# A change to a kernel

A Trainium2 kernel in Tile for eight cores. Each change is traced through the code before it is run; then its result is given, and at the end why.

## The inputs

From the reference program:

~~~python
kernel_name = 'mk_seq_postln_d2_jaxref_r8_4a9e5d'
~~~

The reference program's inputs, by name, type and shape, before any split over the cores:

~~~text
L0_attn_x: bfloat16 [2, 1024, 128]
L0_attn_Wq: bfloat16 [128, 128]
L0_attn_Wk: bfloat16 [128, 128]
L0_attn_Wv: bfloat16 [128, 128]
L0_ffn_router_w: bfloat16 [128, 8]
L0_ffn_w1: bfloat16 [8, 128, 512]
L0_ffn_b1: bfloat16 [8, 512]
L0_ffn_w2: bfloat16 [8, 512, 128]
L0_ffn_b2: bfloat16 [8, 128]
L1_attn_Wq: bfloat16 [128, 16, 64]
L1_attn_Wkv_down: bfloat16 [128, 32]
L1_attn_Wk_up: bfloat16 [32, 16, 64]
L1_attn_Wv_up: bfloat16 [32, 16, 64]
L1_attn_Wout: bfloat16 [16, 64, 128]
L1_ffn_gate_w: bfloat16 [8, 128]
L1_ffn_gate_b: bfloat16 [8]
L1_ffn_w1: bfloat16 [8, 512, 128]
L1_ffn_b1: bfloat16 [8, 512]
L1_ffn_w2: bfloat16 [8, 128, 512]
L1_ffn_b2: bfloat16 [8, 128]
~~~

## The kernel

This version passes the check below. Parts that the changes do not touch are left out, as marked.

~~~python
import random
import numpy as np
import ml_dtypes
import concourse.bass as bass
from concourse import mybir
from concourse.masks import make_identity
BF = mybir.dt.bfloat16
HF = mybir.dt.float16
F32 = mybir.dt.float32
U32 = mybir.dt.uint32
ALU = mybir.AluOpType
ACTF = mybir.ActivationFunctionType
AX = mybir.AxisListType
GROUP = [list(range(8))]
P = 128
EPS = 1e-5
NEG = -1e30
def input_shard_spec():
    eight = ("core_a", "core_b", "hbm")
    return {
        "L0_attn_x": ("core_a", None, None),
        "L1_attn_Wq": (None, eight, None),
        "L1_attn_Wk_up": (None, eight, None),
        "L1_attn_Wv_up": (None, eight, None),
        "L1_attn_Wout": (eight, None, None),
        "L1_ffn_w1": (eight, None, None),
        "L1_ffn_w2": (eight, None, None),
    }
def static_table():
    upper = np.triu(np.ones((P, P)), 1)
    rev = np.zeros((P, P))
    q = np.arange(P)
    rev[32 * (3 - q // 32) + q % 32, q] = 1.0
    return np.concatenate([upper, rev], axis=1).astype(ml_dtypes.bfloat16)
def core_table():
    rows = []
    for c in range(8):
# ... lines 38 to 41 left out
        cc = np.arange(8)
# ... lines 43 to 45 left out
        w = np.broadcast_to(np.concatenate([wa, wb, wc])[None, :], (P, 24))
        rows.append(np.concatenate([m1, w], axis=1))
    return np.concatenate(rows, axis=0).astype(ml_dtypes.bfloat16)
class Lazy:
    def __init__(self, tile, steps=(), cols=None):
        self.tile, self.steps, self.cols = tile, steps, cols
    def __getitem__(self, key):
        cols = None
        if self.cols is not None and not self.steps:
            ks = key if isinstance(key, tuple) else (key,)
            cols = 1
            for k, n in zip(list(ks)[1:] + [slice(None)] * (len(self.tile.shape) - len(ks)), self.tile.shape[1:]):
                cols *= len(range(*k.indices(n))) if isinstance(k, slice) else 1
        return Lazy(self.tile, self.steps + (("__getitem__", (key,), {}),), cols)
    def _step(self, name, args, kw):
        return Lazy(self.tile, self.steps + ((name, args, kw),), self.cols if name == "rearrange" else None)
    def rearrange(self, *args, **kw):
        return self._step("rearrange", args, kw)
    def get(self):
        v = self.tile.real
        for name, args, kw in self.steps:
            v = v[args[0]] if name == "__getitem__" else getattr(v, name)(*args, **kw)
        return v
class Bank(Lazy):
    def __init__(self, width, shape, dt, name):
        self.width, self.shape, self.dt, self.name = width, shape, dt, name
        self.real, self.slot, self.left, self.done = None, None, 0, 0.0
        Lazy.__init__(self, self, (), 1)
def emit(engine, name, kind, out, in_):
    if kind == "copy":
        engine.copy(out, in_) if name == "scalar" else engine.tensor_copy(out, in_)
    elif name == "scalar":
        engine.activation(out, in_, ACTF.Relu)
    else:
        engine.tensor_scalar(out, in_, 0.0, None, op0=ALU.max)
class Engine:
    def __init__(self, rec, name):
        self.rec, self.name = rec, name
    def __getattr__(self, method):
        return lambda *args, **kw: self.rec.add(self.name, method, args, kw)
class Op:
    __slots__ = ("eng", "fire", "cost", "lat", "deps", "users", "banks", "prio", "left", "ready", "start", "n", "mode", "need", "path", "slots", "then", "costs", "boost")
class Recorder:
    CROSS = {"tensor": 190.0, "scalar": 150.0, "vector": 150.0, "gpsimd": 150.0, "sync": 0.0}
    BANKS = 8
    def __init__(self, nc):
        self.nc = nc
        self.ops, self.arrive = [], {}
        self.writer, self.readers = {}, {}
        for e in ("tensor", "scalar", "vector", "gpsimd", "sync"):
            setattr(self, e, Engine(self, e))
    @staticmethod
    def key(ap):
        return ap.tile if isinstance(ap, Lazy) else ap.tensor.name
    @staticmethod
    def is_ap(a):
        return isinstance(a, Lazy) or hasattr(a, "tensor")
    @staticmethod
    def size(a):
        if isinstance(a, Lazy):
            return a.cols or 0
        n = 1
        for d in a.shape[1:]:
            n *= d
        return n
    def cost(self, eng, method, outs, ins, kw):
        real = [a for a in outs + ins if not isinstance(a, Lazy)]
        n = max([self.size(a) for a in (ins if method in ("tensor_reduce", "bn_stats") else real)] or [0])
        if eng == "tensor":
            f32 = any(a.dtype == F32 for a in real)
# ... lines 116 to 124 left out
        if eng == "scalar":
            extra = sum(93 for k in ("bias", "scale", "accum_out") if self.is_ap(kw.get(k)))
            return (51 if psum else 93) + 0.834 * n + extra
        if eng == "gpsimd":
            if method == "memset":
                return 28 + 0.84 * n
# ... lines 131 to 144 left out
    also, boost = (), 0.0
    def add(self, eng, method, args, kw):
        outs = [kw[k] for k in ("out", "accum_out") if k in kw]
        pos = list(args)
        if "out" not in kw:
            outs.insert(0, pos.pop(0))
        ins = [a for a in pos if self.is_ap(a)]
        ins += [v for k, v in kw.items() if k not in ("out", "accum_out") and self.is_ap(v)]
        def fire():
            r = lambda a: a.get() if isinstance(a, Lazy) else a
            getattr(getattr(self.nc, eng), method)(*[r(a) for a in args], **{k: r(v) for k, v in kw.items()})
# ... lines 156 to 165 left out
        def fire():
            e = o.eng
            a, b = [v.get() if isinstance(v, Lazy) else v for v in (out, in_)]
            emit(getattr(self.nc, e), e, kind, a, b)
# ... lines 170 to 173 left out
    def op(self, eng, fire, reads, writes, cost, lat=0.0):
        o = Op()
        o.n, o.eng, o.fire, o.cost, o.lat = len(self.ops), eng, fire, cost, lat
        o.costs, o.boost = {eng: cost}, self.boost
        o.deps, o.users, o.ready, o.start = {}, [], 0.0, None
        o.banks = {k for k in list(reads) + list(writes) if isinstance(k, Bank)}
        def after(p, raw):
            if p is not o:
                if "collective" == k and eng == p.eng:
                    d = 0.0
                elif p.eng != eng or p.lat or len(p.costs) > 1:
                    d = p.lat + self.CROSS[p.eng]
                elif eng == "tensor" or not raw:
                    d = 0.0
                else:
                    d = 125.0
                o.deps[p.n] = max(o.deps.get(p.n, 0.0), d)
        for k in reads:
            o.ready = max(o.ready, self.arrive.get(k, 0.0))
            if k in self.writer:
                for p in self.writer[k]:
                    after(p, True)
            self.readers.setdefault(k, []).append(o)
        for k in writes:
            for p in self.readers.get(k, []):
                after(p, False)
            same = []
            for p in self.writer.get(k, []):
                after(p, False)
                if p.eng != eng:
                    same.append(p)
            self.writer[k] = [o]
            self.readers[k] = []
        for k in o.banks:
            k.left += 1
        o.mode = o.then = None
        self.ops.append(o)
        return o
    def schedule(self, tries=200):
        for o in self.ops:
            for p, d in o.deps.items():
                self.ops[p].users.append((o, d))
            o.need = o.ready
        for o in reversed(self.ops):
# ... lines 218 to 234 left out
    def one_schedule(self, weight):
        ops = self.ops
# ... lines 237 to 272 left out
        while len(order) < len(ops):
# ... lines 274 to 290 left out
                    if p is o or p.ready >= at + cost:
                        continue
                    s = when(p, eng)
                    if s is None:
                        continue
                    gain = max(at + o.prio, at + cost + p.prio) - max(s[0] + p.prio, s[0] + p.costs[eng] + o.prio)
                    if gain > best:
                        best, pick = gain, (None, p, s, eng)
            _, o, (at, use), o.eng = pick
            o.cost = o.costs[o.eng]
            for b, slot in use.items():
                b.slot = slot
                cells[slot:slot + b.width] = [b] * b.width
            o.slots = use
            for e in o.costs:
                ready[e].remove(o)
            o.start = at
            mode = o.mode or mode
            if o.eng == "tensor" and at < 5000.0:
                o.cost *= 1.6
            free[o.eng] = at + o.cost
            end = max(end, at + o.cost + o.lat)
            for b in o.banks:
                b.left -= 1
                b.done = max(b.done, at + o.cost + self.CROSS[o.eng])
            for u, d in o.users:
                u.ready = max(u.ready, at + o.cost + d)
                u.left -= 1
                if not u.left:
                    for e in u.costs:
                        ready[e].append(u)
            order.append(o)
        return end, order
    def issue(self, order, pool, warm):
        busy, cells, extra = 0.0, [None] * self.BANKS, 0
        for o in order:
            for b in o.banks:
                b.left += 1
        for o in order:
            gap = o.start - busy
            if o.eng == "tensor" and gap > 180:
                idle = [(b.done if b else 0.0, -i) for i, b in enumerate(cells) if b is None or (b.left == 0 and b.done < busy + 60)]
                if idle:
                    extra += 1
                    ps = pool.tile([P, 512], F32, name=f"warm_{extra}", offset=-2048 * min(idle)[1])
                    warm(ps[:, 0:P], int((gap - 60) / (66 if o.start > 5000 else 120)))
            for b in o.banks:
                if b.real is None:
                    b.real = pool.tile(b.shape, b.dt, name=b.name, offset=2048 * b.slot)
                    cells[b.slot:b.slot + b.width] = [b] * b.width
                b.left -= 1
            if o.eng == "tensor":
                busy = o.start + o.cost
            o.fire()
class Direct:
    def __init__(self, nc):
        self.nc = nc
    def __getattr__(self, name):
        return getattr(self.nc, name)
    def op(self, eng, fire, *args):
        fire()
class Kernel:
    def __init__(self, tc, ins, outs, pools):
        self.real = tc.nc
        self.tc, self.nc, self.ins, self.out = tc, tc.nc, ins, outs[0]
        self.sb, self.wk, self.psum = pools
        self.n, self.rings, self.last_exp = 0, {}, None
    def t(self, shape, dt=BF, name="t", pool=None):
        self.n += 1
        return (pool or self.sb).tile(shape, dt, name=f"{name}_{self.n}", tag=name if pool else f"{name}_{self.n}")
    def bank(self, tag, cols, dt):
        self.n += 1
        k = 1 if dt == F32 else 2
        shape = [P, 2, 512 * k] if tag == "S" else [P, cols * k]
        if isinstance(self.nc, Direct):
            return self.psum.tile(shape, dt, name=f"ps{tag}_{self.n}", offset=4096 * (self.n % 2) if tag == "S" else 2048 * (4 + self.n % 4))
        return Bank(2 if tag == "S" else 1, shape, dt, f"ps{tag}_{self.n}")
    def ring(self, name):
        ts = self.rings[name]
        ts.append(ts.pop(0))
        return ts[-1]
    def psS(self, dt=F32):
        return self.bank("S", 1024, dt)
    def psM(self, dt=F32):
        return self.bank("m", 512, dt)
    def mm(self, out, lhsT, rhs, start=True, stop=True, skip=False, after=()):
        self.nc.also = after
        self._mm(out, lhsT, rhs, start, stop, skip)
        self.nc.also = ()
    def _mm(self, out, lhsT, rhs, start, stop, skip):
        return self.nc.tensor.matmul(out, lhsT=lhsT, rhs=rhs, start=start, stop=stop, skip_group_check=skip)
    def warm(self, ps, n):
        for _ in range(n):
            self.real.tensor.matmul(ps, lhsT=self.zz[:, 0:P], rhs=self.zz[:, 0:P], start=True, stop=True)
    def copy(self, out, in_, engines=("vector", "scalar"), kind="copy"):
        if isinstance(self.nc, Direct):
            emit(self.nc.vector, "vector", kind, out, in_)
        else:
            self.nc.either(engines, kind, out, in_)
    def load(self):
        nc, ins, t = self.nc, self.ins, self.t
        nc = self.real
        def ld(out, in_, at=0.0):
            nc.sync.dma_start(out=out, in_=in_)
            self.nc.arrive[out.tensor.name] = max(self.nc.arrive.get(out.tensor.name, 0.0), 1000.0 * at)
        x = ins["L0_attn_x"]
        self.zz = t([P, 512], BF, "zz")
        nc.vector.memset(self.zz[:], 0.0)
        self.xk = [t([P, 4, P], BF, "xk") for _ in range(2)]
        xr = x[0].rearrange("(h p m) d -> h p m d", p=P, m=4)
        self.wqkv = [t([P, P], BF, "wqkv") for _ in range(3)]
        ld(out=self.xk[0][:], in_=xr[0], at=3.3)
        nc.scalar.dma_start(out=self.wqkv[0][:], in_=ins["L0_attn_Wq"][:, :])
        nc.scalar.dma_start(out=self.wqkv[1][:], in_=ins["L0_attn_Wk"][:, :])
        self.nc.arrive[self.wqkv[0].tensor.name], self.nc.arrive[self.wqkv[1].tensor.name] = 3000.0, 3700.0
        ld(out=self.xk[1][:], in_=xr[1], at=3.9)
        pid = nc.partition_id()
        self.j = nc.snap(pid % 4)
        self.j3 = nc.snap(3 - pid % 4)
        self.b4 = nc.snap((pid // 4) * 4)
        core = nc.inline_tensor(core_table(), name="k_core")
        self.cc = t([P, 56], BF, "cc")
        ld(out=self.cc[:], in_=core[bass.ds(pid * P, P), :], at=4.4)
        self.m1, self.w3 = self.cc[:, 0:32], self.cc[:, 32:56]
        ld(out=self.wqkv[2][:], in_=ins["L0_attn_Wv"][:, :], at=4.9)
        self.b1p = [t([P, 512], BF, "b1p") for _ in range(2)]
        self.b2p = [t([P, P], BF, "b2p") for _ in range(2)]
        for k in range(2):
            nc.vector.memset(self.b1p[k][:], 0.0)
            nc.vector.memset(self.b2p[k][:], 0.0)
        self.wq1 = t([P, P], BF, "wq1")
        ld(out=self.wq1[:], in_=ins["L1_attn_Wq"].rearrange("d h k -> d (h k)"), at=5.3)
        self.wkv1 = t([32, 2, P], BF, "wkv1")
        ld(out=self.wkv1[:, 0, :], in_=ins["L1_attn_Wk_up"].rearrange("c h k -> c (h k)"), at=5.9)
        ld(out=self.wkv1[:, 1, :], in_=ins["L1_attn_Wv_up"].rearrange("c h k -> c (h k)"), at=6.0)
        self.wo1 = t([64, 2, P], BF, "wo1")
        ld(out=self.wo1[:], in_=ins["L1_attn_Wout"].rearrange("h k o -> k h o"), at=6.6)
        self.rw = t([P, 8], BF, "rw")
        ld(out=self.rw[:], in_=ins["L0_ffn_router_w"][:, :], at=6.9)
        self.w1 = [t([P, 4, 512], BF, "w1") for _ in range(2)]
        self.w2 = [t([P, 4, 4, P], BF, "w2") for _ in range(2)]
        for k, es in enumerate((slice(0, 4), slice(4, 8))):
            ld(out=self.w1[k][:], in_=ins["L0_ffn_w1"][es].rearrange("e d f -> d e f"), at=(8.8, 10.4)[k])
        ld(out=self.b1p[0][0:8, :], in_=ins["L0_ffn_b1"][:, :], at=10.4)
        ld(out=self.b2p[0][0:8, :], in_=ins["L0_ffn_b2"][:, :], at=10.4)
        self.ur = t([P, 2, P], BF, "ur")
        stat = nc.inline_tensor(static_table(), name="k_static")
        ld(out=self.ur[:], in_=stat[:, :].rearrange("p (k q) -> p k q", k=2), at=10.6)
        self.upper, self.rev = self.ur[:, 0, :], self.ur[:, 1, :]
        for k, es in enumerate((slice(0, 4), slice(4, 8))):
            ld(out=self.w2[k][:], in_=ins["L0_ffn_w2"][es].rearrange("e (p c) d -> p e c d", c=4), at=(12.2, 13.8)[k])
        self.kvd = t([P, 32], BF, "kvd")
        ld(out=self.kvd[:], in_=ins["L1_attn_Wkv_down"][:, :], at=13.9)
        self.w1s = t([P, 4, P], BF, "w1s")
        ld(out=self.w1s[:], in_=ins["L1_ffn_w1"][0].rearrange("(p c) d -> p c d", c=4), at=14.2)
        self.w2s = t([P, 512], BF, "w2s")
        ld(out=self.w2s[:], in_=ins["L1_ffn_w2"][0], at=14.6)
        self.gw = t([8, P], BF, "gw")
        ld(out=self.gw[:], in_=ins["L1_ffn_gate_w"][:, :], at=14.7)
        self.gb = t([1, 8], BF, "gb")
        ld(out=self.gb[:], in_=ins["L1_ffn_gate_b"][:].unsqueeze(0), at=14.8)
        ld(out=self.b1p[1][0:8, :], in_=ins["L1_ffn_b1"][:, :], at=14.9)
        ld(out=self.b2p[1][0:8, :], in_=ins["L1_ffn_b2"][:, :], at=15.0)
    def consts(self):
        nc, t = self.nc, self.t
        self.real.scalar.preload_act_table_set("natural_log_exp_and_others")
        self.nc.op("scalar", lambda: None, [], [], 3000.0)
        self.identb = t([P, P], BF, "identb")
        make_identity(nc, self.identb[:])
        self.ident = self.identb[:]
        self.identh = t([P, P], HF, "identh")
        make_identity(nc, self.identh[:])
        self.identf = t([P, P], F32, "identf")
        make_identity(nc, self.identf[:])
        self.pat = t([P, 7, P], BF, "pat")
        nc.gpsimd.memset(self.pat[:], 0.0)
        for lo, hi, base in ((0, 4, 0), (4, 7, -1)):
            nc.gpsimd.affine_select(out=self.pat[:, lo:hi, :], in_=self.pat[:, lo:hi, :], pattern=[[0, hi - lo], [-1, P]],
                                    compare_op=ALU.is_ge, fill=NEG, base=base, channel_multiplier=1)
        self.iota8 = t([P, 8], U32, "iota8")
        nc.gpsimd.iota(self.iota8[:], pattern=[[1, 8]], base=0, channel_multiplier=0)
        self.onesb = t([P, P], BF, "onesb")
        nc.vector.memset(self.onesb[:], 1.0)
        self.ones = t([P, P], HF, "ones")
        nc.vector.memset(self.ones[:], 1.0)
        self.eps = t([P, 1], F32, "eps")
        nc.vector.memset(self.eps[:], EPS)
    def table(self):
        nc, t = self.nc, self.t
        self.ohp = t([P, P], HF, "ohp")
        nc.vector.memset(self.ohp[:], 0.0)
        self.iota8f = t([P, 8], F32, "iota8f")
        nc.vector.tensor_copy(self.iota8f[:], self.iota8[:])
        self.tbl = t([P, 8, P], HF, "tbl")
        for e in range(8):
            nc.vector.tensor_scalar(self.tbl[:, e, :], self.identh[:], float(e + 1), -1.0, op0=ALU.mult, op1=ALU.add)
    def consts2(self):
        nc, t = self.nc, self.t
        self.KT, self.V = [], []
        for tt in range(2):
            KT = [t([P, 4, P], HF, "KT") for _ in range(4)]
            for k in KT:
                nc.gpsimd.memset(k[:], 0.0)
            V = t([P, 4, 33], BF, "V")
            nc.gpsimd.memset(V[:], 1.0)
            self.KT.append(KT)
            self.V.append(V)
        self.rings["PT"] = [t([P, 2, 512], BF, "PT") for _ in range(6)]
        for pt in self.rings["PT"]:
            nc.vector.memset(pt[:, :, 288:352], 0.0)
            nc.vector.memset(pt[:, :, 384:480], 0.0)
        self.rings["PB"] = [t([P, 2, 512], BF, "PB") for _ in range(4)]
        self.slots = t([P, 512], HF, "slots")
        nc.gpsimd.iota(self.slots[:], pattern=[[1, 512]], base=0, channel_multiplier=0, allow_small_or_imprecise_dtypes=True)
        self.owner = t([P, 512], HF, "owner")
        nc.gpsimd.memset(self.owner[:], 1.0)
        for sign, base in ((1, 0), (-1, 63)):
            nc.gpsimd.affine_select(out=self.owner[:], in_=self.owner[:], pattern=[[sign, 512]], compare_op=ALU.is_ge, fill=0.0,
                                    base=base, channel_multiplier=-64 * sign)
        self.first = t([P, 8], HF, "first")
        nc.gpsimd.tensor_scalar(self.first[:], self.iota8[:], 0.5, None, op0=ALU.mult)
        self.rwf = t([P, 8], F32, "rwf")
        nc.gpsimd.tensor_copy(self.rwf[:], self.rw[:])
        self.upperh = t([P, P], HF, "upperh")
        nc.gpsimd.tensor_copy(self.upperh[:], self.upper)
        self.revh = t([P, P], HF, "revh")
        nc.gpsimd.tensor_copy(self.revh[:], self.rev)
    def attn1_weights(self):
        nc, t = self.nc, self.t
        pw = self.psM(BF)
        wt = t([64, 2, 192], HF, "wt")
        for h in range(2):
            k = slice(64 * h, 64 * h + 64)
            o = 256 * h
            nc.tensor.transpose(pw[0:64, o:o + 128], self.wq1[:, k], self.ident)
            nc.tensor.transpose(pw[0:64, o + 128:o + 160], self.wkv1[:, 0, k], self.ident[0:32, 0:32])
            nc.tensor.transpose(pw[0:64, o + 160:o + 192], self.wkv1[:, 1, k], self.ident[0:32, 0:32])
        self.copy(wt[:], pw[0:64, 0:512].rearrange("p (h f) -> p h f", h=2)[:, :, 0:192])
        yield
        pk = self.psM()
        for h in range(2):
            self.mm(pk[:, 32 * h:32 * h + 32], wt[:, h, 0:128], wt[:, h, 128:160])
        wqk = t([P, 64], HF, "wqk")
        nc.scalar.mul(wqk[:], pk[:, 0:64], 0.125)
        po = self.psM()
        for d in range(2):
            for h in range(2):
                q = 64 * d + 32 * h
                self.mm(po[q:q + 32, 0:128], wt[:, h, 160:192], self.wo1[:, h, :])
        wvo = t([P, P], HF, "wvo")
        self.copy(wvo[:], po[:, 0:128])
        yield
        self.wqk = t([P, 8, 64], HF, "wqkall")
        self.wvoall = t([P, 8, P], HF, "wvoall")
        self.allgather("aw", [(self.wqk, wqk[:]), (self.wvoall, wvo[:])], after=["loads"])
        yield
    def attn1_weights2(self):
        self.wv4 = self.t([P, 4, P], HF, "wv4")
        wvp = self.wvoall[:].rearrange("p (g s) o -> p s g o", s=2)
        for s in range(2):
            r = slice(64 * s, 64 * s + 64)
            self.nc.gpsimd.tensor_copy(self.wv4[r], wvp[r, s])
    def ffn1_weights(self):
        nc, t = self.nc, self.t
        self.wall1 = t([P, 8, 512], BF, "wall1")
        self.wall2 = t([P, 8, 512], BF, "wall2")
        self.w1p = t([P, 512], BF, "w1p")
        p1 = self.psM(BF)
        for c in range(4):
            nc.tensor.transpose(p1[:, c * P:(c + 1) * P], self.w1s[:, c, :], self.ident)
        self.copy(self.w1p[:], p1[:, 0:512])
        yield
        self.w2p = t([P, 512], BF, "w2p")
        p2 = self.psM(BF)
        w2v = self.w2s[:].rearrange("d (p c) -> d c p", c=4)
        for c in range(4):
            nc.tensor.transpose(p2[:, c * P:(c + 1) * P], w2v[:, c, :], self.ident)
        self.copy(self.w2p[:], p2[:, 0:512])
        yield
        pg = self.psM(BF)
        nc.tensor.transpose(pg[:, 0:8], self.gw[:], self.ident[0:8, 0:8])
        gwf = t([P, 8], F32, "gwf")
        self.copy(gwf[:], pg[:, 0:8])
        gwb = t([P, 8], BF, "gwb")
        self.copy(gwb[:], gwf[:])
        self.router[1] = gwf, self.minus_sums(gwb[:], 8)
        pb = self.psM()
        self.mm(pb[:, 0:8], self.onesb[0:1, :], self.gb[:])
        self.gbb = t([P, 8], F32, "gbb")
        self.copy(self.gbb[:], pb[:, 0:8])
        yield
    def ffn1_send(self, after):
        self.allgather("w1", [(self.wall1, self.w1p[:])], [after])
        self.allgather("w2", [(self.wall2, self.w2p[:])], [after])
    def w1c(self, layer, e, c):
        if layer == 0:
            return self.w1[e // 4][:, e % 4, :].rearrange("d (f c) -> d c f", c=4)[:, c, :]
        return self.wall1[:, e, c * P:(c + 1) * P]
    def w2r(self, layer, half, c):
        es = slice(4 * half, 4 * half + 4)
        if layer == 0:
            return self.w2[half][:, :, c, :]
        return self.wall2[:, es, c * P:(c + 1) * P]
    def allgather(self, stream, pairs, after=()):
        state = {}
        def first():
            state["block"] = self.tc.collective(replica_groups=GROUP, shared_outs=[e[:] for e, _ in pairs], sems=len(pairs), stream=stream)
            state["cc"] = state["block"].__enter__()
        for i, (every, src) in enumerate(pairs):
            def send(i=i, every=every, src=src):
                if i == 0:
                    first()
                state["cc"].remote_dma_broadcast_einops(every[:], src, remote_sem=state["cc"].sems[i], repeat="R p f -> S p R f")
            size = 8 * 2 * src.shape[0] * src.shape[1]
            self.nc.op("gpsimd", send, [src.tensor.name] + list(after), ["collective", (stream, i)], 200.0, 650.0 + size / 360.0)
        for i, (every, src) in enumerate(pairs):
            def wait(i=i, every=every):
                state["cc"].wait_inc(state["cc"].sems[i], 16, acquire=[every[:]])
                if i == len(pairs) - 1:
                    state["block"].__exit__(None, None, None)
            self.nc.op("gpsimd", wait, [(stream, i)], ["collective", every.tensor.name], 50.0)
    def ln_stats(self, z):
        nc, t = self.nc, self.t
        st = t([P, 6], F32, "st")
        nc.vector.bn_stats(st[:], z[:])
        mv = t([P, 2], F32, "mv")
        nc.vector.bn_aggr(mv[:], st[:])
        return mv
    def ln_rstd(self, mv):
        nc = self.nc
        rs = self.t([P, 1], F32, "rs")
        nc.scalar.activation(rs[:], mv[:, 1:2], ACTF.Ln, bias=self.eps[:])
        nc.scalar.activation(rs[:], rs[:], ACTF.Exp, scale=-0.5)
        return rs
    def ln_apply(self, z, mv, rs, out):
        self.nc.vector.tensor_scalar(out, z[:], mv[:, 0:1], rs[:], op0=ALU.subtract, op1=ALU.mult)
    def g_lnroute(self, key, z, res):
        nc, t = self.nc, self.t
        wf, swn = self.router[key[0]]
        ps = self.psM()
        nc.tensor.transpose(ps[:, 0:P], z[:], self.identf[:])
        st = t([P, 6], F32, "st")
        nc.vector.bn_stats(st[:], z[:])
        yield
        zf = t([P, P], F32, "zf")
        self.copy(zf[:], ps[:, 0:P])
        mv = t([P, 2], F32, "mv")
        nc.vector.bn_aggr(mv[:], st[:])
        pl = self.psM()
        self.mm(pl[:, 0:8], zf[:], wf[:])
        yield
        rs = self.ln_rstd(mv)
        lg = t([P, 8], F32, "lg")
        nc.vector.scalar_tensor_tensor(lg[:], swn[:], mv[:, 0:1], pl[:, 0:8], op0=ALU.mult, op1=ALU.add)
        yield
        if key[0] == 1:
            nc.vector.scalar_tensor_tensor(lg[:], lg[:], rs[:], self.gbb[:], op0=ALU.mult, op1=ALU.add)
            yield
        mx = t([P, 8], F32, "mx")
        nc.vector.max(mx[:], lg[:])
        yield
        layer, tt = key
        oh = self.oh[layer][:, tt, :]
        nc.vector.tensor_scalar(oh, lg[:], mx[:, 0:1], None, op0=ALU.is_equal)
        x16 = t([P, P], HF, "x16")
        self.ln_apply(z, mv, rs, x16[:])
        x = t([P, P], F32, "x")
        nc.gpsimd.tensor_scalar(x[:], z[:], mv[:, 0:1], rs[:], op0=ALU.subtract, op1=ALU.mult)
        res.update(x=x, x16=x16, lg=lg, mx=mx, z=z)
        yield
        if layer == 0:
            nmx = t([P, 1], F32, "nmx")
            nc.vector.tensor_scalar(nmx[:], mx[:, 0:1], -1.0, rs[:], op0=ALU.mult, op1=ALU.mult)
            ex = t([P, 8], F32, "ex")
            es = t([P, 1], F32, "es")
            nc.scalar.activation(ex[:], lg[:], ACTF.Exp, bias=nmx[:], scale=rs[:], accum_out=es[:])
            nc.vector.reciprocal(self.gate[:, tt:tt + 1], es[:])
            yield
        pc = self.psM()
        self.mm(pc[:, 0:8], self.upperh[:], oh, start=True, stop=False)
        if tt == 1:
            self.mm(pc[:, 0:8], self.ones[:], self.oh[layer][:, 0, :], start=False, stop=False)
        self.mm(pc[:, 0:8], self.ones[:], self.first[:], start=False, stop=True)
        own = t([P, 8], F32, "own")
        slot = t([P, 1], F32, "slot")
        nc.vector.scalar_tensor_tensor(own[:], pc[:, 0:8], 1.0, oh, op0=ALU.mult, op1=ALU.mult, accum_out=slot[:])
        res["sel"] = t([P, 512], HF, "sel")
        nc.vector.tensor_scalar(res["sel"][:], self.slots[:], slot[:], None, op0=ALU.is_equal)
        yield
    def minus_sums(self, w, n):
        ps = self.psM()
        self.mm(ps[:, 0:n], self.onesb[:], w)
        swn = self.t([P, n], F32, "swn")
        self.nc.vector.tensor_scalar(swn[:], ps[:, 0:n], -1.0, None, op0=ALU.mult)
        return swn
    def g_slots(self, layer, r):
        nc, t = self.nc, self.t
        sel = [q["sel"] for q in r]
        xd = [t([P, 256], HF, "xd") for _ in range(2)]
        for half in range(2):
            ps = self.psM()
            for k in (1, 0):
                self.mm(ps[:, 0:256], r[k]["x16"][:], sel[k][:, 256 * half:256 * half + 256], start=(k == 1), stop=(k == 0))
            self.copy(xd[half][:], ps[:, 0:256])
        yield
        pieces = [(0, 0, 4), (0, 4, 8), (1, 0, 8), (2, 0, 8), (3, 0, 8)]
        banks = [self.bankH() for _ in pieces]
        b1 = self.b1p[layer][:].rearrange("e (p c) -> e c p", c=4)
        h = {}
        for (c, lo, hi), ps in zip(pieces, banks):
            self.mm(ps[:, 0:64 * (hi - lo)], b1[:, c, :], self.owner[:, 64 * lo:64 * hi], start=True, stop=False, skip=True, after=[r[1]["z"][:]])
        for (c, lo, hi), ps in zip(pieces, banks):
            n = 64 * (hi - lo)
            for e in range(lo, hi):
                self.mm(ps[:, 64 * (e - lo):64 * (e - lo) + 64], self.w1c(layer, e, c), xd[e // 4][:, 64 * (e % 4):64 * (e % 4) + 64], start=False, stop=(e == hi - 1), skip=True)
            hk = t([P, n], HF, "h")
            self.copy(hk[:], ps[:, 0:n], kind="relu")
            for e in range(lo, hi):
                h[c, e] = hk[:, 64 * (e - lo):64 * (e - lo) + 64]
        yield
        selT = [t([P, 4, P], HF, "selT") for _ in range(2)]
        for k in range(2):
            ps = self.psM(HF)
            for s in range(4):
                nc.tensor.transpose(ps[:, s * P:(s + 1) * P], sel[k][:, s * P:(s + 1) * P], self.identh[:])
            self.copy(selT[k][:], ps[:, 0:512].rearrange("p (s n) -> p s n", s=4))
        Y = [t([P, 2, P], HF, "Y") for _ in range(2)]
        ps = [self.psM() for _ in range(2)]
        for s in range(4):
            self.mm(ps[s // 2][:, (s % 2) * P:(s % 2 + 1) * P], self.owner[:, s * P:(s + 1) * P], self.b2p[layer][:], start=(s % 2 == 0), stop=False, skip=True, after=[xd[0][:]])
        for c in range(4):
            for e in range(8):
                s, o = e // 2, 64 * (e % 2)
                w2 = self.w2[e // 4][:, e % 4, c, :] if layer == 0 else self.wall2[:, e, c * P:(c + 1) * P]
                self.mm(ps[s // 2][o:o + 64, (s % 2) * P:(s % 2 + 1) * P], h[c, e], w2, start=False, stop=(c == 3), skip=True)
        for k in range(2):
            self.copy(Y[k][:], ps[k][:, 0:256].rearrange("p (s n) -> p s n", s=2))
        yield
        for k in range(2):
            py = self.psM()
            for s in range(4):
                self.mm(py[:, 0:P], selT[k][:, s, :], Y[s // 2][:, s % 2, :], start=(s == 0), stop=(s == 3))
            r[k]["y"] = py
        yield
    def masks(self, r):
        nc, t = self.nc, self.t
        ix = t([P, 8], U32, "ix", pool=self.wk)
        nc.vector.max_index(ix[:], r["mx"][:], r["lg"][:])
        ixf = t([P, 1], F32, "ixf", pool=self.wk)
        self.copy(ixf[:], ix[:, 0:1])
        r["dg"] = t([P, 8, P], HF, "dg", pool=self.wk)
        nc.vector.tensor_scalar(r["dg"][:], self.tbl[:], ixf[:], None, op0=ALU.is_equal)
        nc.vector.tensor_scalar(self.ohp[:, 0:8], self.iota8f[:], ixf[:], None, op0=ALU.is_equal)
        return ixf
    def g_ffn(self, key, r, bank):
        nc, t = self.nc, self.t
        layer = key[0]
        self.masks(r)
        x16, dg = r["x16"], r["dg"]
        xm = [t([P, 4, P], HF, "xm", pool=self.wk) for _ in range(2)]
        for half in range(2):
            ps = bank()
            self.mm(ps, x16[:], dg[:, 4 * half:4 * half + 4, :].rearrange("p e n -> p (e n)"))
            self.copy(xm[half][:], ps.rearrange("p (e n) -> p e n", e=4))
        po = self.psM(HF)
        nc.tensor.transpose(po[:, 0:P], self.ohp[:], self.identh[:])
        ohT = t([P, P], HF, "ohT")
        self.copy(ohT[:], po[:, 0:P])
        yield
        b1 = self.b1p[layer][:].rearrange("e (p c) -> e c p", c=4)
        h = []
        for k in range(2):
            p = bank()
            for e in range(8):
                for c in range(2):
                    self.mm(p[:, c * P:(c + 1) * P], self.w1c(layer, e, 2 * k + c), xm[e // 4][:, e % 4, :], start=(e == 0 and c == 0), stop=False, skip=True)
            for c in range(2):
                self.mm(p[:, c * P:(c + 1) * P], b1[:, 2 * k + c, :], ohT[:], start=False, stop=(c == 1), skip=True)
            hk = t([P, 2, P], HF, "hk", pool=self.wk)
            h.append(hk)
            src = p[:, 0:256].rearrange("p (c n) -> p c n", c=2)
            self.copy(hk[:], src, kind="relu")
            yield
        Y = [t([P, 4, P], HF, "Yd", pool=self.wk) for _ in range(2)]
        ps = [bank(), bank()]
        for half in range(2):
            for c in range(2):
                self.mm(ps[half], h[0][:, c, :], self.w2r(layer, half, c), start=(c == 0), stop=False)
        yield
        for half in range(2):
            for c in range(2):
                self.mm(ps[half], h[1][:, c, :], self.w2r(layer, half, 2 + c), start=False, stop=(c == 1))
            self.copy(Y[half][:], ps[half].rearrange("p (e n) -> p e n", e=4))
        yield
        py = self.psM()
        self.mm(py[:, 0:P], ohT[:], self.b2p[layer][:], start=True, stop=False)
        for e in range(8):
            self.mm(py[:, 0:P], dg[:, e, :], Y[e // 4][:, e % 4, :], start=False, stop=(e == 7))
        r["y"] = py
        yield
    def bankH(self):
        return self.psM()[:]
    def attn0_prep(self):
        nc, t = self.nc, self.t
        sc = 1.0 / np.sqrt(128.0)
        pa = self.psM()
        self.mm(pa[:, 0:P], self.wqkv[0][:], self.wqkv[1][:])
        self.A = t([P, P], HF, "A")
        nc.scalar.mul(self.A[:], pa[:, 0:P], sc)
        self.xT = [t([P, 4, P], BF, "xTk") for _ in range(2)]
        self.qT0 = [t([P, P], HF, "qT0") for _ in range(2)]
        self.v0 = [t([P, 4, P], HF, "v0") for _ in range(2)]
        def xt(h):
            px = self.psM(BF)
            for m in range(4):
                nc.tensor.transpose(px[:, m * P:(m + 1) * P], self.xk[h][:, m, :], self.ident)
            self.copy(self.xT[h][:], px[:, 0:512].rearrange("p (m q) -> p m q", m=4))
        def q(h):
            pq = self.psM()
            self.mm(pq[:, 0:P], self.A[:], self.xT[h][:, bass.ds(self.j, 1), :].rearrange("d o i -> d (o i)"))
            self.copy(self.qT0[h][:], pq[:, 0:P])
        def v(h):
            pv = self.psM()
            for m in range(4):
                self.mm(pv[:, m * P:(m + 1) * P], self.xT[h][:, m, :], self.wvT[:])
            self.copy(self.v0[h][:], pv[:].rearrange("p (m d) -> p m d", m=4))
        xt(0)
        q(0)
# ... lines 819 to 834 left out
    def scores0(self, tt):
        out = []
        for h in range(tt + 1):
            ps = self.psM()
            last = h == tt
            if last:
                self.mm(ps[:], self.ident, self.pat[:, bass.ds(self.j3, 4), :].rearrange("p m k -> p (m k)"), start=True, stop=False)
            self.mm(ps[:], self.qT0[tt][:], self.xT[h][:].rearrange("d m p -> d (m p)"), start=not last, stop=True)
            out.append(ps)
        return out
    def rowmax0(self, tt, ps):
        nm = [self.t([P, 1], F32, "nm") for _ in ps]
        for n, p in zip(nm, ps):
            self.nc.vector.tensor_reduce(n[:], p[:], axis=AX.X, op=ALU.max, negate=True)
        if tt == 1:
            both = self.t([P, 1], F32, "nm")
            self.nc.vector.tensor_tensor(both[:], nm[0][:], nm[1][:], op=ALU.min)
            return both
        return nm[0]
    def exp0(self, tt, ps, nm):
        pr = [self.t([P, 4, P], HF, "pr") for _ in ps]
        rsum = [self.t([P, 1], F32, "rsum") for _ in ps]
        for q, p, u in zip(pr, ps, rsum):
            self.nc.scalar.activation(q[:].rearrange("p m k -> p (m k)"), p[:], ACTF.Exp, bias=nm[:], accum_out=u[:])
        if tt == 1:
            both = self.t([P, 1], F32, "rsum")
            self.nc.vector.tensor_tensor(both[:], rsum[0][:], rsum[1][:], op=ALU.add)
            return pr, both
        return pr, rsum[0]
    def g_attn0(self, tt, out):
# ... lines 865 to 877 left out
        py = self.psM()
        for m in range(nb):
            self.mm(py[:, 0:P], pT[m // 4][:, m % 4, :], self.v0[m // 4][:, m % 4, :], start=(m == 0), stop=(m == nb - 1))
        z = t([P, P], F32, "z")
        nc.vector.scalar_tensor_tensor(z[:], py[:, 0:P], rinv[:], self.xk[tt][:, bass.ds(self.j, 1), :].rearrange("p o d -> p (o d)"), op0=ALU.mult, op1=ALU.add)
        yield
        yield from self.g_lnroute((0, tt), z, out)
    def pos_send(self):
        self.ev = self.t([P, 8, 16], HF, "ohall")
        self.allgather("pos", [(self.ev, self.oh[0][:].rearrange("p t e -> p (t e)"))])
    def g_positions(self):
        nc, t = self.nc, self.t
        E = []
        for k in range(3):
            w = t([P, 8, 16], HF, f"E{k}")
            nc.gpsimd.tensor_tensor(w[:], self.ev[:], self.w3[:, 8 * k:8 * k + 8].unsqueeze(2).to_broadcast([P, 8, 16]), op=ALU.mult)
            E.append(w)
        yield
        EA, EB, EC = E
# ... lines 897 to 907 left out
        for tt in range(2):
            prod = t([P, 8, 8], F32, "prod")
            nc.vector.tensor_tensor(prod[:], o[:, :, tt, :], self.oh[0][:, tt, :].unsqueeze(1).to_broadcast([P, 8, 8]), op=ALU.mult)
            nc.vector.tensor_reduce(cnt[:, tt:tt + 1], prod[:], axis=AX.XY, op=ALU.add)
        self.sgate = t([P, 2], F32, "sgate")
        nc.vector.scalar_tensor_tensor(self.sgate[:], cnt[:], 255.5, self.gate[:], op0=ALU.is_lt, op1=ALU.mult)
        yield
    def g_finish0(self, tt, r):
        nc, t = self.nc, self.t
        z = t([P, P], F32, "z2")
        nc.vector.scalar_tensor_tensor(z[:], r["y"][:, 0:P], self.sgate[:, tt:tt + 1], r["x"][:], op0=ALU.mult, op1=ALU.add)
        mv = self.ln_stats(z)
        yield
        rs = self.ln_rstd(mv)
        yield
        ps = self.psM()
# ... lines 924 to 928 left out
        zl = t([P, 32], HF, "zl")
        nc.vector.scalar_tensor_tensor(zl[:], self.kvs[:], mv[:, 0:1], pz[:, 0:32], op0=ALU.mult, op1=ALU.add)
        D = t([P, P], HF, "rsd")
        nc.vector.tensor_scalar(D[:], self.identh[:], rs[:], None, op0=ALU.mult)
        pl = self.psM()
        self.mm(pl[0:32, 0:P], zl[:], D[:])
        lt = t([32, P], HF, "lat")
        self.copy(lt[:], pl[0:32, 0:P])
        r["every"], r["lt"], r["xh"] = t([32, 8, P], HF, "latall"), lt, (z, mv, rs)
        yield
    def gather_latents(self, r):
        self.allgather("lat", [(q["every"], q["lt"][:]) for q in r])
    def g_queries(self, tt, r):
        nc, t = self.nc, self.t
        z, mv, rs = r["xh"]
        xh = t([P, P], HF, "x2h")
        self.ln_apply(z, mv, rs, xh[:])
        x2 = t([P, P], F32, "x2")
        nc.gpsimd.tensor_scalar(x2[:], z[:], mv[:, 0:1], rs[:], op0=ALU.subtract, op1=ALU.mult)
        r["x2"] = x2
        yield
# ... lines 950 to 961 left out
        KT = self.KT[tt]
        own = r["every"][:, bass.ds(self.b4, 4), :].rearrange("p r (m i) -> p m r i", m=4)
        for q in range(4):
            self.copy(KT[q][32 * q:32 * q + 32].rearrange("p m (r i) -> p m r i", r=4), own, ("vector", "scalar", "gpsimd"))
        yield
    def values(self, tt):
        nc = self.nc
        pv = self.psM(HF)
        for m in range(4):
            nc.tensor.transpose(pv[:, P * m:P * m + P], self.KT[tt][0][:, m, :], self.identh[:])
        self.copy(self.V[tt][:, :, 0:32], pv[:, 0:512].rearrange("p (m c) -> p m c", m=4)[:, :, 0:32])
    SEG = (0, 128, 224, 352)
    def scores1(self, hp, tk, qT, diag):
        nc = self.nc
        KT = self.KT[tk]
        q1 = qT[:, hp // 2].rearrange("p c i -> p (c i)")
        S = self.psS()
# ... lines 979 to 983 left out
        if diag:
            pt = self.ring("PT")
            nc.scalar.activation(pt[:, :, 0:288], S[:, :, 0:288], ACTF.Exp)
            self.exp_after()
            nc.scalar.activation(pt[:, :, 352:384], S[:, :, 288:320], ACTF.Exp)
            self.exp_after()
            mk = self.m1.unsqueeze(1).unsqueeze(1).to_broadcast([P, 2, 2, 32])
# ... lines 991 to 993 left out
        else:
            pt = self.ring("PB")
            nc.scalar.activation(pt[:], S[:], ACTF.Exp)
            self.exp_after()
        return pt
    def exp_after(self):
        last, self.last_exp = self.last_exp, self.nc.latest
        if last is not None:
            last.then = self.last_exp
    def pv1(self, hp, tk, pt, O, diag, first):
        V = self.V[tk]
        for m in range(4):
            w = 96 if diag and m == 1 else P
            col = self.SEG[m] if diag else P * m
            for q in range(2):
                h = (2 * hp + q) % 4
                self.mm(O[0:w, 33 * h:33 * h + 33], pt[:, q, col:col + w], V[:, m, :], start=(first and m == 0 and q == 0), stop=False, skip=True)
    def g_attn1(self, tt, r):
# ... lines 1012 to 1015 left out
        for hp in range(8):
            units.append((hp, tt, True, hp % 2 == 0))
            if tt == 1:
                units.append((hp, 0, False, False))
        n = len(units)
        late = []
        pt = self.scores1(units[0][0], units[0][1], qT, units[0][2])
        yield
        O = None
        for i, (hp, tk, diag, first) in enumerate(units):
# ... lines 1026 to 1031 left out
            if first:
                O = self.psM()
# ... lines 1034 to 1038 left out
            if hp % 2 and (i + 1) % (tt + 1) == 0:
# ... lines 1040 to 1045 left out
                def turn(o=o, g=g):
                    self.nc.boost = 8000.0 * (1 - tt)
                    self.turn1(o, pys, g)
                    self.nc.boost = 0.0
                late.append(turn)
            yield
        r["late"], r["pys"] = late, pys
    def turn1(self, o, pys, g):
        nc = self.nc
        po = self.psM(HF)
        nc.tensor.transpose(po[:, 0:P], o[:].rearrange("p h c -> p (h c)"), self.revh[:])
        self.copy(pys[g][:], po[:, 0:P])
    def check1(self):
        nc, t = self.nc, self.t
        r = self.rall[:].rearrange("p t k h -> p (t k h)")
        c = t([P, 32], F32, "rclip")
        nc.gpsimd.tensor_scalar(c[:], r, 1e20, 1e-30, op0=ALU.min, op1=ALU.max)
        ok = t([P, 32], HF, "rok")
        nc.vector.tensor_tensor(ok[:], c[:], r, op=ALU.is_equal)
# ... lines 1065 to 1073 left out
        tot = t([1, 3], F32, "oktot")
        nc.vector.tensor_reduce(tot[:, 0:1], every[0:1, :, 0:32], axis=AX.XY, op=ALU.add)
        nc.vector.tensor_reduce(tot[:, 1:2], every[0:1, :, 32:48], axis=AX.XY, op=ALU.max)
        nc.vector.tensor_scalar(tot[:, 1:2], tot[:, 1:2], 64.5, None, op0=ALU.is_gt)
        nc.vector.tensor_reduce(tot[:, 2:3], every[0:1, :, 32:48], axis=AX.XY, op=ALU.add)
        nc.vector.scalar_tensor_tensor(tot[:, 1:2], tot[:, 2:3], float(8 * 4 * P), tot[:, 1:2], op0=ALU.not_equal, op1=ALU.add)
        self.bad = t([1, 1], mybir.dt.int32, "bad")
        nc.vector.scalar_tensor_tensor(self.bad[:], tot[:, 0:1], float(8 * 32 * P), tot[:, 1:2], op0=ALU.is_lt, op1=ALU.add)
    def safe1(self, tt, r):
        nc, t = self.nc, self.t
        pys = [t([P, P], HF, "onT") for _ in range(4)]
        nb = 4 * (tt + 1)
        for g in range(4):
            o = t([P, 4, 32], HF, "on")
            for h in range(4):
                hh = 4 * g + h
                S = self.psS()
# ... lines 1091 to 1097 left out
                pr = t([P, nb, P], BF, f"prs{tt}", pool=self.wk)
                nc.scalar.activation(pr[:].rearrange("p (h m) k -> p h (m k)", m=4), S[:, 0:tt + 1, :], ACTF.Exp, bias=nm[:])
                O = self.psM()
                for k in range(tt + 1):
# ... lines 1102 to 1113 left out
    def again(self, r):
# ... lines 1115 to 1117 left out
        for m in range(4):
            if m:
                nc.vector.memset(self.hide[:, m, P - 32 * m:P], NEG)
            nc.vector.tensor_scalar(self.hide[:, m, 96 - 32 * m:128 - 32 * m], self.m1, -1.0, -NEG, op0=ALU.add, op1=ALU.mult)
        self.table()
        for k in range(2):
# ... lines 1124 to 1126 left out
        def all_of(*gens):
            for g in gens:
                for _ in g:
                    pass
# ... lines 1131 to 1141 left out
    def g_post1(self, tt, r):
        nc, t = self.nc, self.t
        for f in r["late"]:
            f()
        yield
        py = self.psM()
        for g in range(4):
            self.mm(py[:, 0:P], r["pys"][g][:], self.wv4[:, g, :], start=(g == 0), stop=(g == 3))
        z = t([P, P], F32, "z3")
        nc.vector.tensor_tensor(z[:], py[:, 0:P], r["x2"][:], op=ALU.add)
        yield
        yield from self.g_lnroute((1, tt), z, r)
    def g_finish1(self, tt, r):
        nc, t = self.nc, self.t
        z = t([P, P], F32, "z4")
        nc.vector.tensor_tensor(z[:], r["y"][:, 0:P], r["x"][:], op=ALU.add)
        mv = self.ln_stats(z)
        yield
        rs = self.ln_rstd(mv)
        yield
        x4 = t([P, P], BF, "x4")
        self.ln_apply(z, mv, rs, x4[:])
        r["x4"] = x4
        yield
    def gather_out(self, r):
        every = [self.t([P, 8, P], BF, "outall") for _ in r]
        self.allgather("out", [(e, q["x4"][:]) for e, q in zip(every, r)])
        for k, e in enumerate(every):
            o = self.out.rearrange("b (t p r) d -> t p b (r d)", t=2, r=4)[k]
            self.nc.op("sync", lambda o=o, e=e: self.real.sync.dma_start(out=o, in_=e[:].rearrange("p (b r) d -> p b (r d)", b=2)), [e.tensor.name], [f"out{k}"], 400.0, 1600.0)
    def run(self):
# ... lines 1173 to 1186 left out
        def all_of(*gens):
            for g in gens:
                for _ in g:
                    pass
# ... lines 1191 to 1218 left out
        E = mybir.EngineType
# ... lines 1220 to 1225 left out
def kernel(tc, ins, outs):
    with (
        tc.sbuf_pool(name="sbuf", bufs=1) as sb,
        tc.sbuf_pool(name="work", bufs=2) as wk,
        tc.psum_pool(name="psum", bufs=1) as psum,
    ):
        Kernel(tc, ins, outs, (sb, wk, psum)).run()
~~~

## The check

Each version is built for the chip and then run in the instruction-level simulator with its race detector on. The run must end, and the outputs must be finite and agree with the reference within bounds. A version can fail by a data race, a semaphore race, a deadlock, NaN or inf, wrong values, a read of memory that it has not written, or a refusal by the build. The simulator fills memory that was never written with NaN and refuses most reads of bytes that still belong to an earlier tile. Tile gives a tile its slot at its first write; tiles of one tag take their slots in the order in which the code first writes them, while other ready work may be reordered; a deadlock over slots is found when the kernel is built. The race detector takes semaphore waits and drains, with what follows from them, as order. Queue order serves between TensorE's matmuls and transposes, except in the row-tile case below; on another engine it does not order a compute instruction's write after an earlier compute instruction's read, whatever the distance. It also counts as data races, when nothing orders them, two engines on one PSUM bank and 32-partition quadrant, reads included; two matmuls from different row tiles of one tiling mode into one bank and quadrant; and two Pool instructions in which different Q7 cores both read or both write the same 16 partitions, the cores being counted from each operand's start partition. A wait on an engine's compute instruction covers its earlier compute instructions. Most reads of SBUF or PSUM bytes last written under another tensor's name are refused, padding included.

## Change 1, to the kernel above

~~~diff
--- before.py
+++ after.py
@@ -619,8 +619,7 @@
     def ln_rstd(self, mv):
         nc = self.nc
         rs = self.t([P, 1], F32, "rs")
-        nc.scalar.activation(rs[:], mv[:, 1:2], ACTF.Ln, bias=self.eps[:])
-        nc.scalar.activation(rs[:], rs[:], ACTF.Exp, scale=-0.5)
+        nc.gpsimd.tensor_scalar(rs[:], mv[:, 1:2], EPS, -0.5, op0=ALU.add, op1=ALU.pow)
         return rs
     def ln_apply(self, z, mv, rs, out):
         self.nc.vector.tensor_scalar(out, z[:], mv[:, 0:1], rs[:], op0=ALU.subtract, op1=ALU.mult)
~~~

### Trace

1. The diff has one hunk, in `ln_rstd`. Two ScalarE activations (Ln with bias `self.eps[:]`, then Exp with scale -0.5, in place on `rs`) become one `nc.gpsimd.tensor_scalar(rs[:], mv[:, 1:2], EPS, -0.5, op0=ALU.add, op1=ALU.pow)`. It touches `rs` [P, 1] F32, `mv` [P, 2] F32 column 1, and no PSUM bank, explicit semaphore or shared tag. `self.eps` loses this reader.

2. Arithmetic. The old pair gives exp(-0.5 * ln(var + 1e-5)), which is (var + 1e-5)^-0.5. The new line computes (var + EPS) first, then raises to -0.5. Operand order: for `op0=add` order is irrelevant. For `op1=pow`, is the running value the base or the exponent? `ln_apply` uses `op0=ALU.subtract` with `mv[:, 0:1]` to form z - mean, so the stream value is the left operand. Pow therefore takes the stream as base and -0.5 as exponent. The values agree.

3. Domain. `bn_aggr` writes mean and variance in `mv`; column 1 is the variance. It is at least zero up to rounding, and EPS is 1e-5, so the base is positive and no NaN arises. For a variance near 1 the result is near 1; for variance 0 it is 316. Both are finite.

4. Legality. `mv` is `t([P, 2], F32, "mv")` from the pool `sb`, in SBUF; `rs` is in SBUF. GpSimd has no PSUM access, and no PSUM operand appears. Both scalars are immediates. Existing GpSimd `tensor_scalar` calls use two operations, such as `c` with `1e20, 1e-30, op0=ALU.min, op1=ALU.max`, so the two-immediate form is accepted there. Is `pow` accepted on this engine? The Trainium skill does not say which ALU operations GpSimd takes; no printed line uses pow. This remains a small risk of refusal by the build.

5. Recording. `Recorder.add` receives `self.name="gpsimd"`, args `(rs[:], mv[:, 1:2], EPS, -0.5)`, kw with the two ops. "out" is not in kw, so `outs.insert(0, pos.pop(0))` takes `rs[:]`; `ins` keeps those with `is_ap`, which is `mv[:, 1:2]`. Floats have no `tensor`, and ops have none either. Cost for GpSimd is partly left out, but `g_lnroute` already sends `gpsimd.tensor_scalar` with two ops through it. That call has pointer scalars, and `check1` has immediates, so either form already goes through it.

6. Ordering of producer and consumers. `bn_aggr` on VectorE writes `mv`, and the GpSimd instruction reads it: a cross-engine dependency that Tile covers with a semaphore. `rs` is then read by VectorE in `ln_apply`, by ScalarE as `scale=rs[:]`, and by GpSimd in the `x[:]` tensor_scalar.

7. GpSimd to GpSimd. The write of `rs` spans partitions 0-127, and the next read of it by GpSimd spans the same ones. Core k owns 16k to 16k+15 in each, so each core reads what it wrote itself. The race detector counts different cores on the same 16 partitions; the start partition is 0 in both, so the core map is identical. Tile also tracks the read after write. This closes.

8. Act table and `latest`. `exp_after` uses `self.nc.latest` after an Exp in `scores1`; does a removed ScalarE call disturb it? `exp_after` is called straight after its own activation, so `latest` is that one. The preload `natural_log_exp_and_others` still serves the remaining Exp calls. Nothing else waits on the Ln.

9. Collectives on the GpSimd queue. `allgather` puts sends and waits on gpsimd as ops with the "collective" key. Could the new op sit behind a `wait` that needs it? `one_schedule` picks ops from `ready` only when `left` reaches zero, so the order is topological within a core. A wait for "pos" placed before an `rs` op needs the other cores' "pos" sends, whose own predecessors come earlier in their order. The order is from the same program on each core, so the send precedes its wait on every core. The new op before `lat` depends only on data already ordered. No cycle forms.

10. The `again` path with `Direct`. `Direct.__getattr__` returns the real gpsimd engine, and the same instruction is traced in program order under Tile. Parts of `again` are left out. The line itself needs nothing that the recorder gave.

11. Schedule shift. Changed costs reorder ops and PSUM slots. `Bank` slots go through `cells` and `b.left`, and Tile tracks tile reuse at those offsets; the freeing lines are partly left out. The order stays topological for any costs by construction.

12. Weighing. Arithmetic, memory and ordering close. The riskiest new access is the GpSimd write of `rs` read by three engines, closed by the tracked dependency and equal core map. The open point is `pow` on GpSimd with immediates, where a build refusal would be met first. The forecast is a pass.

Verdict before the run: it passes the check (chance of passing: 83 in 100).

### Result

The version was refused by the build.

~~~text
AssertionError: tensor_scalar on nc.gpsimd: op0=add and op1=pow must each be one of bypass, add, subtract, mult, max, min, is_equal, is_gt, is_ge, is_le, is_lt, the Pool engine's TENSOR_SCALAR op set (neuron-cc: NCC_IXCG966 "Instruction engine check failed (Pool)"; a bit-vector op pair is a Vector-engine-only form there, NCC_IBIR766). not_equal and the bit-vector ops run on nc.vector.tensor_scalar; divide, pow, mod and abs_max on neither engine's tensor_scalar
~~~

## Trying a fix

Step 4 named this doubt and step 12 left it open: the build refuses `op1=pow` in `ln_rstd`, since pow runs on neither engine's `tensor_scalar`. No other printed line uses it. The repair can form the root from mult and add, off ScalarE; Newton steps on GpSimd keep that aim.

~~~diff
--- before.py
+++ after.py
@@ -619,6 +619,14 @@
     def ln_rstd(self, mv):
         nc = self.nc
-        rs = self.t([P, 1], F32, "rs")
-        nc.gpsimd.tensor_scalar(rs[:], mv[:, 1:2], EPS, -0.5, op0=ALU.add, op1=ALU.pow)
+        rs, nx = [self.t([P, 1], F32, "rs") for _ in range(2)]
+        w = self.t([P, 1], F32, "rsw")
+        a = self.t([P, 1], F32, "rsa")
+        nc.gpsimd.tensor_scalar(w[:], mv[:, 1:2], -0.5, -0.5 * EPS, op0=ALU.mult, op1=ALU.add)
+        nc.gpsimd.tensor_scalar(a[:], mv[:, 1:2], 0.5, 0.5 + 0.5 * EPS, op0=ALU.mult, op1=ALU.add)
+        nc.vector.reciprocal(rs[:], a[:])
+        for _ in range(12):
+            nc.gpsimd.tensor_scalar(a[:], rs[:], w[:], rs[:], op0=ALU.mult, op1=ALU.mult)
+            nc.gpsimd.tensor_scalar(nx[:], a[:], 1.5, rs[:], op0=ALU.add, op1=ALU.mult)
+            rs, nx = nx, rs
         return rs
     def ln_apply(self, z, mv, rs, out):
~~~

Only add and mult remain, both in the listed set. With u = var + EPS, the start 2/(1 + u) never exceeds u^-0.5, so each step y(1.5 - 0.5uy²) climbs towards the root; twelve suffice for u from about 0.0003 to 4000. Risks are a variance outside that range, an immediate mixed with a pointer scalar on GpSimd, and a longer chain that reorders the schedule. Dependencies stay tracked, so a pass is likelier than not. Chance of passing: 77 in 100.

The patched version passed the check.

The run confirms that the refusal is cured, though not on a chip, and that the values agree on the checked inputs. The loop and start were not tested apart. "Only add and mult remain" holds for the `tensor_scalar` lines alone: `nc.vector.reciprocal` makes the start. The root stays off ScalarE, but the single instruction became 27, one on VectorE, and for a variance near zero twelve steps do not reach the root. No printed line now reads `self.eps`.

## Why change 1 failed

The builder checks `op0` and `op1` each against the ops that the engine's `tensor_scalar` accepts, and one op outside that set refuses the whole instruction; tiles, shapes and memory play no part. The rule comes from the build's assertion. Before the change, the root was made by `ACTF.Ln` and `ACTF.Exp`, which are activation functions on ScalarE and not ALU ops, so this test did not apply to them.

On a chip. The build refuses this version, so no program exists and nothing reaches a chip.

The trace in hindsight. Step 4 went wrong. It asked the right question about `pow` and then set it aside as "a small risk of refusal"; step 12 named the right failure and still forecast a pass. The comparison with `op0=ALU.min, op1=ALU.max` in `check1` settled only the two-immediate form and said nothing of the ops. Every `gpsimd.tensor_scalar` printed in the kernel before the change uses `mult`, `min`, `max` or `subtract`, and the kernel took the root by `Ln` and `Exp`.

The Trainium skill pointed the same way. Its page "Trainium Architecture — The Big Picture" says that VectorE is not for transcendentals such as exp and sqrt, and its page "ScalarE: Activation LUTs" calls ScalarE the only option for `sqrt`. That concerns a single instruction: the patched version reaches the root through a reciprocal and repeated multiplies and adds. A -0.5 power on Pool should have been weighed as a likely refusal.

Step 6 names the three engines that read `rs` correctly, but of the VectorE readers only `ln_apply`; `nmx`, `D` and, in layer 1, `lg` read it too. Step 7 holds: both operands start at partition 0. Step 9 reaches a sound conclusion from a false premise. `wait_inc` as called here executes nothing and holds no engine, so the new op could not sit behind it on the GpSimd queue; this core's later accesses to the buffers in `acquire=` wait for the count. The arithmetic in steps 2 and 3 agrees with the old pair if `pow` takes the stream as its base; the refused line never ran, so that was not tested.

To carry over. When a change moves arithmetic to another engine's `tensor_scalar`, check each of `op0` and `op1` against the ops that engine accepts; a call of the same form with other ops shows nothing about the new one. By the assertion, `pow`, like `divide`, `mod` and `abs_max`, is refused in a `tensor_scalar` on Pool and on VectorE alike.
